# A change to a kernel

A Trainium2 kernel in raw Bass. Each change is traced through the code before it is run; then its result is given, and at the end why.

## The inputs

From the reference program:

~~~python
kernel_name = 'mk_macaron_d2_jaxref_r8_fb8bf7'
~~~

The reference program's inputs, by name, type and shape:

~~~text
L0_attn_x: float32 [1, 2048, 128]
L0_attn_qkv_w: float32 [384, 128]
L0_attn_qkv_b: float32 [384]
L0_attn_proj_w: float32 [128, 128]
L0_attn_proj_b: float32 [128]
L0_ffn_gate_w: float32 [8, 128]
L0_ffn_w1: float32 [8, 128, 128]
L0_ffn_b1: float32 [8, 128]
L0_ffn_w2: float32 [8, 128, 128]
L0_ffn_b2: float32 [8, 128]
L0_ffn_w3: float32 [8, 128, 128]
L0_ffn_b3: float32 [8, 128]
L0_ffn_sw1: float32 [256, 128]
L0_ffn_sw2: float32 [256, 128]
L0_ffn_sw3: float32 [128, 256]
L1_attn_q_w: float32 [128, 128]
L1_attn_q_b: float32 [128]
L1_attn_k_w: float32 [128, 128]
L1_attn_k_b: float32 [128]
L1_attn_v_w: float32 [128, 128]
L1_attn_v_b: float32 [128]
L1_attn_o_w: float32 [128, 128]
L1_attn_o_b: float32 [128]
L1_attn_ln1_w: float32 [128]
L1_attn_ln1_b: float32 [128]
L1_attn_ln2_w: float32 [128]
L1_attn_ln2_b: float32 [128]
L1_attn_dec_w: float32 [128, 16]
L1_attn_dec_b: float32 [16]
L1_attn_f1_w: float32 [128, 512]
L1_attn_f1_b: float32 [512]
L1_attn_f2_w: float32 [512, 128]
L1_attn_f2_b: float32 [128]
L1_ffn_w_router: float32 [128, 8]
L1_ffn_w1: float32 [8, 128, 256]
L1_ffn_w3: float32 [8, 128, 256]
L1_ffn_w2: float32 [8, 256, 128]
L1_ffn_sw1: float32 [128, 256]
L1_ffn_sw3: float32 [128, 256]
L1_ffn_sw2: float32 [256, 128]
~~~

## The kernel

This version passes the check below. Parts that the changes do not touch are left out, as marked.

~~~python
import concourse.bass as bass
from concourse import mybir
from contextlib import ExitStack
F32 = mybir.dt.float32
BF16 = mybir.dt.bfloat16
ALU = mybir.AluOpType
ACT = mybir.ActivationFunctionType
AX = mybir.AxisListType
P = 128
D = 128
T = 2048
TILES = T // P
CHUNK = 512
# ... lines 14 to 21 left out
HD = D // H
# ... lines 23 to 36 left out
    def __init__(self, engine, sem, before=0):
        self.engine, self.sem, self.before, self.count = engine, sem, before, 0
# ... lines 39 to 44 left out
        self.nc, self.stack, self.calls = nc, stack, 0
        self.in_use, self.cleared, self.free = [], [], []
    def sb(self, name, shape, dt=F32, stack=None):
        return (stack or self.stack).enter_context(self.nc.sbuf_tensor(name, shape, dt))
    def sem(self, name):
        handle = self.free.pop() if self.free else self.stack.enter_context(self.nc.semaphore(f"{name}_{self.calls}"))
        self.in_use.append(handle)
        return handle
# ... lines 53 to 159 left out
def layer_norm(m, src, dst, scale=None, bias=None):
# ... lines 161 to 164 left out
    with ExitStack() as stack:
# ... lines 166 to 177 left out
        def _(dve):
# ... lines 179 to 185 left out
            for c in range(CHUNKS):
# ... lines 187 to 189 left out
                nc.vector.tensor_scalar(var[:, t], total2[:, t], 1.0 / D, LN_EPS, ALU.mult, ALU.add).then_inc(var_ready, 1)
# ... lines 191 to 208 left out
        def _(act):
# ... lines 210 to 212 left out
            for c in range(CHUNKS):
# ... lines 214 to 217 left out
                else:
                    nc.scalar.activation(out, m.ps[:, c, :], ACT.Identity, bias=bias, scale=scale).then_inc(stored, 1)
            act.wait_ge(stored, CHUNKS)
class Prepare:
# ... lines 222 to 270 left out
        step = Chain(dve, self.s_norm_steps, c * self.STEPS_NORM)
# ... lines 272 to 276 left out
    def variances(self, dve, c):
        nc = self.m.nc
        step = Chain(dve, self.s_norm_steps, c * self.STEPS_NORM + 2)
        dve.wait_ge(self.s_squared, c + 1)
        step(nc.vector.reduce_sum(self.total2[:, :], self.square[:, :, :], AX.X))
        nc.vector.tensor_scalar(self.var[:, :], self.total2[:, :], 1.0 / D, LN_EPS, ALU.mult, ALU.add)\
# ... lines 283 to 292 left out
        step = Chain(dve, self.s_route_steps, c * self.route_steps())
# ... lines 294 to 302 left out
        step = Chain(dve, self.s_route_steps, c * self.route_steps() + 1)
# ... lines 304 to 312 left out
    def rank_gates(self, dve, c):
        nc, m = self.m.nc, self.m
        step = Chain(dve, self.s_route_steps, c * self.route_steps() + 6)
# ... lines 316 to 319 left out
        step(nc.vector.tensor_tensor(self.outranked[:, :, :, :], self.higher[:, :, :, :], self.tied[:, :, :, :], ALU.add))
# ... lines 321 to 325 left out
        step = Chain(dve, self.s_route_steps, c * self.route_steps() + 11)
# ... lines 327 to 387 left out
def moe0(m):
# ... lines 389 to 397 left out
    with ExitStack() as stack:
# ... lines 399 to 484 left out
        def _(act):
            prep.squares(act, 0)
            prep.store_xT(act, 0)
            def chunk(c, more):
# ... lines 489 to 491 left out
                for e in range(E):
# ... lines 493 to 495 left out
                    nc.scalar.activation(hid[:, e % 2, :], m.ps[:, HB, :], ACT.Silu, bias=m.b1[:, e:e + 1])\
# ... lines 497 to 500 left out
                    nc.scalar.activation(x3b[:, e % 2, :], m.ps[:, TB, :], ACT.Identity, bias=m.b3[:, e:e + 1])\
# ... lines 502 to 510 left out
        def _(dve):
# ... lines 512 to 519 left out
            def chunk(c, more):
# ... lines 521 to 533 left out
                def product(e):
# ... lines 535 to 538 left out
                    nc.vector.scalar_tensor_tensor(out=prod[:, e % 2, :], in0=m.ps[:, YB, :], scalar=m.b2[:, e:e + 1],
                                                   in1=x3m[:, e % 2, :], op0=ALU.add, op1=ALU.mult).then_inc(prod_ready, 1)
# ... lines 541 to 545 left out
                for e in range(E):
# ... lines 547 to 551 left out
                    if e == 1:
                        dve.wait_ge(prod_ready, c * E + 1)
                        dve.wait_ge(sh_out, c + 1)
                        nc.vector.tensor_tensor(acc[:, 0, :], m.ps[:, ZB, :], prod[:, 0, :], ALU.add).then_inc(first_sum, 1)
# ... lines 556 to 574 left out
                nc.vector.scalar_tensor_tensor(out=x_t, in0=m.ps[:, HB, :], scalar=0.5, in1=x_t,
                                               op0=ALU.mult, op1=ALU.add).then_inc(x_updated, 1)
# ... lines 577 to 580 left out
        def _(pool):
            prep.rstds(pool, 0)
            prep.exps(pool, 0)
            def chunk(c, more):
                for e in range(1, E):
# ... lines 586 to 590 left out
                    nc.gpsimd.tensor_tensor(acc[:, e % 2, :], acc[:, (e - 1) % 2, :], prod[:, e % 2, :], ALU.add)\
# ... lines 592 to 599 left out
def moe1(m):
# ... lines 601 to 606 left out
    with ExitStack() as stack:
# ... lines 608 to 668 left out
        def _(dve):
# ... lines 670 to 676 left out
            def chunk(c, more):
                x_t = m.X[:, bass.ts(c, TPC), :]
                cw = m.cw[:, bass.ts(c, TPC), :]
                def add(e):
# ... lines 681 to 683 left out
                    for j in range(TPC):
                        last = nc.vector.scalar_tensor_tensor(out=x_t[:, j, :], in0=m.ps[:, YB[e % 2], j * P:(j + 1) * P],
                                                              scalar=cw[:, j, e:e + 1], in1=x_t[:, j, :],
                                                              op0=ALU.mult, op1=ALU.add)
                    last.then_inc(y_used, 1)
                for e in range(NE):
# ... lines 690 to 696 left out
                    if e >= 1:
                        add(e - 1)
# ... lines 699 to 713 left out
                add(NE - 1)
# ... lines 715 to 724 left out
def softmax_attention(m, w):
# ... lines 726 to 732 left out
    proj, f32_ready, hi_ready, steps = m.sem("proj"), m.sem("f32_ready"), m.sem("hi_ready"), m.sem("part_steps")
# ... lines 734 to 737 left out
    with ExitStack() as stack:
# ... lines 739 to 743 left out
        def _(pe):
            for n, (s, c) in enumerate(jobs):
                if n >= 2:
                    pe.wait_ge(hi_ready, n - 1)
                nc.tensor.matmul(m.ps[:, n % 2, :], m.qkvT[:, s, :], m.xT[:, c * CHUNK:(c + 1) * CHUNK],
                                 start=True, stop=True).then_inc(proj, 1)
# ... lines 750 to 756 left out
        def _(act):
            for n, (s, c) in enumerate(jobs):
                act.wait_ge(proj, n + 1)
                if n >= 2:
                    act.wait_ge(parts_ready, n - 1)
                nc.scalar.activation(full[:, n % 2, :], m.ps[:, n % 2, :], ACT.Identity, bias=m.qk_bias[:, s:s + 1],
# ... lines 763 to 768 left out
        def _(dve):
            step = Chain(dve, steps)
            nc.vector.memset(values[:, :, :, :, HD:VC], 1.0).then_inc(ones_set, 1)
            for n, (s, c) in enumerate(jobs):
# ... lines 773 to 780 left out
                if n % 2 == 1:
                    dve.wait_ge(v_ready, c + 1)
                    for j in range(TPC):
                        nc.vector.tensor_tensor(
                            values[:, :, c * TPC + j, :, 0:HD],
                            m.ps[:, 2 + c, j * P:(j + 1) * P].rearrange("p (g h e) -> p g h e", h=GH, e=HD),
                            m.v_bias[:, :].rearrange("p (g h e) -> p g h e", h=GH, e=HD), ALU.add).then_inc(v_stored, 1)
# ... lines 788 to 811 left out
    with ExitStack() as stack:
# ... lines 813 to 1001 left out
        def _(act):
# ... lines 1003 to 1018 left out
            low = 64
            nc.scalar.activation(k2[low:ROWS_M, :, :], own_row[low:ROWS_M, :].unsqueeze(2).to_broadcast([ROWS_M - low, GH, T]),
# ... lines 1021 to 1049 left out
                nc.vector.tensor_tensor(neg_rest[:, 1, :, :], neg_rest[:, 0, :, :], out[:, :, :, 1], ALU.subtract)\
                    .then_inc(max_steps, 1)
                dve.wait_ge(max_steps, u * 6 + 5)
                nc.vector.tensor_copy(out[:, :, :, 2], neg_rest[:, 1, :, :]).then_inc(max_steps, 1)
                dve.wait_ge(max_steps, u * 6 + 6)
                if not first:
                    dve.wait_ge(max_loaded, DMAS_M * u)
                nc.vector.transpose(neg_turned[:, :, :].rearrange("p j t -> p t j"), neg_part[:, :, :]).then_inc(max_turned, 1)
                dve.wait_ge(max_turned, u + 1)
            dve.wait_ge(fixed, 1)
            maxima(0, True)
            with dve.Fori(1, UNITS) as u:
                maxima(u)
    m.stage()
    out_turned, inv_ready, att_ready, att_turned = m.sem("out_turned"), m.sem("inv_ready"), m.sem("att_ready"), m.sem("att_turned")
    attT_ready, projected, bias_added, x_updated = m.sem("attT_ready"), m.sem("projected"), m.sem("bias_added"), m.sem("x_updated")
    with ExitStack() as stack:
        inv = m.sb("inv_den", [P, TPC, GH], stack=stack)
        att = m.sb("att", [P, TILES, D], stack=stack)
        attT = m.sb("attT", [P, T], stack=stack)
        xb = m.sb("xb", [P, 2, TPC, D], stack=stack)
        block = stack.enter_context(nc.Block())
        @block.tensor
        def _(pe):
            for qc in range(CHUNKS):
                for g in range(GROUPS):
                    n = qc * GROUPS + g
                    if n >= 2:
                        pe.wait_ge(att_ready, n - 1)
                    for j in range(TPC):
                        last = nc.tensor.transpose(m.ps[:, n % 2, j * P:(j + 1) * P],
                                                   outs[:, g * CHUNKS + qc, j * P:(j + 1) * P], m.ident[:, :])
                    last.then_inc(out_turned, 1)
                pe.wait_ge(att_ready, (qc + 1) * GROUPS)
                for j in range(TPC):
                    last = nc.tensor.transpose(m.ps[:, 2 + qc % 2, j * P:(j + 1) * P], att[:, qc * TPC + j, :], m.ident[:, :])
                last.then_inc(att_turned, 1)
                pe.wait_ge(attT_ready, qc + 1)
                if qc >= 2:
                    pe.wait_ge(bias_added, qc - 1)
                for j in range(TPC):
                    t = qc * TPC + j
                    last = nc.tensor.matmul(m.ps[:, 4 + qc % 2, j * P:(j + 1) * P], attT[:, t * P:(t + 1) * P],
                                            m.projT[:, 0, :], start=True, stop=True)
                last.then_inc(projected, 1)
        @block.scalar
        def _(act):
            for qc in range(CHUNKS):
                act.wait_ge(att_turned, qc + 1)
                nc.scalar.activation(attT[:, qc * CHUNK:(qc + 1) * CHUNK], m.ps[:, 2 + qc % 2, :], ACT.Copy)\
                    .then_inc(attT_ready, 1)
        @block.vector
        def _(dve):
            for qc in range(CHUNKS):
                for g in range(GROUPS):
                    n = qc * GROUPS + g
                    dve.wait_ge(out_turned, n + 1)
                    turned = m.ps[:, n % 2, :].rearrange("p (t h r) -> p t h r", h=GH, r=32)
                    if n >= 1:
                        dve.wait_ge(att_ready, n)
                    nc.vector.reciprocal(inv[:, :, :], turned[:, :, :, HD]).then_inc(inv_ready, 1)
                    dve.wait_ge(inv_ready, n + 1)
                    dst = att[:, qc * TPC:(qc + 1) * TPC, g * GH * HD:(g + 1) * GH * HD].rearrange("p t (h e) -> p t h e", e=HD)
                    nc.vector.tensor_tensor(dst, turned[:, :, :, 0:HD],
                                            inv[:, :, :].unsqueeze(3).to_broadcast([P, TPC, GH, HD]), ALU.mult)\
                        .then_inc(att_ready, 1)
                dve.wait_ge(projected, qc + 1)
                x_t = m.X[:, qc * TPC:(qc + 1) * TPC, :]
                nc.vector.tensor_tensor(xb[:, qc % 2, :, :], m.ps[:, 4 + qc % 2, :].rearrange("p (t d) -> p t d", d=D),
                                        m.proj_bias[:, :].unsqueeze(1).to_broadcast([P, TPC, D]), ALU.add).then_inc(bias_added, 1)
                dve.wait_ge(bias_added, qc + 1)
                nc.vector.tensor_tensor(x_t, x_t, xb[:, qc % 2, :, :], ALU.add).then_inc(x_updated, 1)
    att_stack.close()
    kv_stack.close()
def decay_attention(m):
    nc = m.nc
    tag = m.stage()
    proj, clipped, exped = m.sem("proj"), m.sem("clipped"), m.sem("exped")
    steps, feat_ready = m.sem("feat_steps"), m.sem("feat_ready")
    with ExitStack() as outer:
        phi = m.sb("phi" + tag, [P, 2, T], stack=outer)
# ... lines 1131 to 1136 stand in the diff
            sig = m.sb("sig" + tag, [P, CHUNK], stack=stack)
            jobs = [(s, c) for c in range(CHUNKS) for s in range(3)]
            weights = [m.q_w, m.k_w, m.dec_rep]
            block = stack.enter_context(nc.Block())
            @block.tensor
            def _(pe):
                for n, (s, c) in enumerate(jobs):
                    if n >= 4:
                        pe.wait_ge(feat_ready, n - 3)
                    nc.tensor.matmul(m.ps[:, n % 4, :], weights[s][:, :], m.xT[:, c * CHUNK:(c + 1) * CHUNK],
                                     start=True, stop=True).then_inc(proj, 1)
            @block.scalar
# ... lines 1149 to 1157 stand in the diff
                        if n >= 2:
                            act.wait_ge(feat_ready, n - 1)
                        nc.scalar.activation(elow[:, n % 2, :], m.ps[:, n % 4, :], ACT.Exp, bias=m.neg_dec_b[:, 0:1],
                                             scale=-1.0).then_inc(exped, 1)
            @block.vector
            def _(dve):
                step = Chain(dve, steps)
                for n, (s, c) in enumerate(jobs):
                    t = slice(c * CHUNK, (c + 1) * CHUNK)
                    bank = m.ps[:, n % 4, :]
                    if s < 2:
# ... lines 1169 to 1176 stand in the diff
                    else:
                        dve.wait_ge(exped, n + 1)
                        step(nc.vector.tensor_scalar(one_plus[:, :], elow[:, n % 2, :], 1.0, None, ALU.add))
                        step(nc.vector.reciprocal(sig[:, :], one_plus[:, :]))
                        nc.vector.tensor_scalar(lam[:, t], sig[:, :], LAM_MIN, None, ALU.max).then_inc(feat_ready, 1)
                        dve.wait_ge(feat_ready, n + 1)
        m.stage()
        v_ready, kv_ready, fwd_ready, bwd_ready = m.sem("v_ready"), m.sem("kv_ready"), m.sem("fwd_ready"), m.sem("bwd_ready")
        both_ready, qs_ready, summed, num_done = m.sem("both_ready"), m.sem("qs_ready"), m.sem("summed"), m.sem("num_done")
        edge, steps2, attT_ready, o_ready, ob_ready, x_ready = (m.sem("edge"), m.sem("steps"), m.sem("attT_ready"),
                                                                 m.sem("o_ready"), m.sem("ob_ready"), m.sem("x_ready"))
        with ExitStack() as stack:
            kv = m.sb("kv" + tag, [P, 2, T], stack=stack)
            fwd = m.sb("fwd" + tag, [P, 2, T], stack=stack)
            bwd = m.sb("bwd" + tag, [P, 2, T], stack=stack)
            both = fwd
            qs = m.sb("qs" + tag, [P, 2, T], stack=stack)
            den = m.sb("den" + tag, [P, 2, CHUNK], stack=stack)
            attT = m.sb("attT" + tag, [P, T], stack=stack)
            ob = m.sb("ob" + tag, [P, 2, TPC, D], stack=stack)
            block = stack.enter_context(nc.Block())
            def weigh(dve, v):
                dve.wait_ge(both_ready, v + 1)
                if v >= 2:
                    dve.wait_ge(summed, v - 1)
                nc.vector.tensor_tensor(qs[:, v % 2, :], phi[:, 0, :], both[:, v % 2, :], ALU.mult).then_inc(qs_ready, 1)
            @block.tensor
            def _(pe):
                def values_of(v):
                    for c in range(CHUNKS):
                        if v >= 1:
                            pe.wait_ge(kv_ready, (v - 1) * CHUNKS + c + 1)
# ... lines 1209 to 1217 stand in the diff
                    for c in range(CHUNKS):
                        if v < HD:
                            last = nc.tensor.matmul(m.ps[:, c, :], m.pick[:, v, :], qs[:, v % 2, c * CHUNK:(c + 1) * CHUNK],
                                                    start=(v == 0), stop=(v == HD - 1))
                        else:
                            last = nc.tensor.matmul(m.ps[:, 4 + c, :], m.same_head[:, :], qs[:, v % 2, c * CHUNK:(c + 1) * CHUNK],
                                                    start=True, stop=True)
                    last.then_inc(summed, 1)
                for c in range(CHUNKS):
                    pe.wait_ge(attT_ready, c + 1)
                    for j in range(TPC):
                        t = c * TPC + j
                        last = nc.tensor.matmul(m.ps[:, c, j * P:(j + 1) * P], attT[:, t * P:(t + 1) * P], m.o_w[:, :],
                                                start=True, stop=True)
                    last.then_inc(o_ready, 1)
            @block.vector
            def _(dve):
                step = Chain(dve, steps2)
                nc.vector.memset(bwd[:, 0, T - 1:T], 0.0).then_inc(edge, 1)
                nc.vector.memset(bwd[:, 1, T - 1:T], 0.0).then_inc(edge, 1)
                for v in range(VC):
                    if v < HD:
                        for c in range(CHUNKS):
                            t = slice(c * CHUNK, (c + 1) * CHUNK)
                            dve.wait_ge(v_ready, v * CHUNKS + c + 1)
                            nc.vector.scalar_tensor_tensor(out=kv[:, v % 2, t], in0=m.ps[:, 4 + c, :], scalar=m.v1_bias[:, v:v + 1],
                                                           in1=phi[:, 1, t], op0=ALU.add, op1=ALU.mult).then_inc(kv_ready, 1)
                        dve.wait_ge(kv_ready, (v + 1) * CHUNKS)
                        src = kv[:, v % 2, :]
                    else:
                        src = phi[:, 1, :]
                    if v >= 2:
                        dve.wait_ge(qs_ready, v - 1)
                    nc.vector.tensor_tensor_scan(fwd[:, v % 2, :], lam[:, :], src, 0.0, ALU.mult, ALU.add).then_inc(fwd_ready, 1)
                    nc.vector.tensor_tensor_scan(bwd[:, v % 2, 0:T - 1][:, ::-1], src[:, 1:T][:, ::-1], lam[:, 1:T][:, ::-1],
                                                 0.0, ALU.add, ALU.mult).then_inc(bwd_ready, 1)
                    if v >= 1:
                        weigh(dve, v - 1)
                weigh(dve, VC - 1)
                for c in range(CHUNKS):
                    t = slice(c * CHUNK, (c + 1) * CHUNK)
                    dve.wait_ge(summed, VC)
                    step(nc.vector.tensor_scalar(den[:, 0, :], m.ps[:, 4 + c, :], DEN_EPS, None, ALU.max))
                    step(nc.vector.reciprocal(den[:, 1, :], den[:, 0, :]))
                    nc.vector.tensor_tensor(attT[:, t], m.ps[:, c, :], den[:, 1, :], ALU.mult).then_inc(attT_ready, 1)
                    dve.wait_ge(attT_ready, c + 1)
                for c in range(CHUNKS):
                    dve.wait_ge(o_ready, c + 1)
                    if c >= 2:
                        dve.wait_ge(x_ready, c - 1)
                    nc.vector.tensor_tensor(ob[:, c % 2, :, :], m.ps[:, c, :].rearrange("p (t d) -> p t d", d=D),
                                            m.o_bias[:, :].unsqueeze(1).to_broadcast([P, TPC, D]), ALU.add).then_inc(ob_ready, 1)
                    dve.wait_ge(ob_ready, c + 1)
                    x_t = m.xn[:, c * TPC:(c + 1) * TPC, :]
                    nc.vector.tensor_tensor(x_t, x_t, ob[:, c % 2, :, :], ALU.add).then_inc(x_ready, 1)
            @block.gpsimd
            def _(pool):
                pool.wait_ge(edge, 2)
                for v in range(VC):
                    pool.wait_ge(fwd_ready, v + 1)
                    pool.wait_ge(bwd_ready, v + 1)
                    nc.gpsimd.tensor_tensor(both[:, v % 2, :], fwd[:, v % 2, :], bwd[:, v % 2, :], ALU.add).then_inc(both_ready, 1)
def gelu_ffn(m):
    nc = m.nc
    tag = m.stage()
    a_ready, hid_ready, y_ready, res_ready, yb_ready, x_ready = (m.sem("a_ready"), m.sem("hid_ready"), m.sem("y_ready"),
                                                                 m.sem("res_ready"), m.sem("yb_ready"), m.sem("x_ready"))
    with ExitStack() as stack:
        hid = m.sb("fhid" + tag, [P, 2, FFN, CHUNK], stack=stack)
        res = m.sb("fres" + tag, [P, 2, TPC, D], stack=stack)
        yb = m.sb("fyb" + tag, [P, 2, TPC, D], stack=stack)
        block = stack.enter_context(nc.Block())
        @block.tensor
        def _(pe):
            def up(c):
                for i in range(FFN):
                    if c >= 1:
                        pe.wait_ge(hid_ready, (c - 1) * FFN + i + 1)
                    nc.tensor.matmul(m.ps[:, i, :], m.f1_w[:, i * P:(i + 1) * P], m.xT[:, c * CHUNK:(c + 1) * CHUNK],
                                     start=True, stop=True).then_inc(a_ready, 1)
# ... lines 1298 to 1310 left out
        def _(act):
            for c in range(CHUNKS):
                for i in range(FFN):
# ... lines 1314 to 1316 left out
                    nc.scalar.activation(hid[:, c % 2, i, :], m.ps[:, i, :], ACT.Gelu, bias=m.f1_b[:, i:i + 1]).then_inc(hid_ready, 1)
        @block.vector
        def _(dve):
            for c in range(CHUNKS):
# ... lines 1321 to 1323 left out
                nc.vector.tensor_tensor(res[:, c % 2, :, :], m.X[:, t, :], m.xn[:, t, :], ALU.add).then_inc(res_ready, 1)
                dve.wait_ge(y_ready, c + 1)
                nc.vector.tensor_tensor(yb[:, c % 2, :, :], m.ps[:, 4 + c % 2, :].rearrange("p (t d) -> p t d", d=D),
                                        m.f2_bias[:, :].unsqueeze(1).to_broadcast([P, TPC, D]), ALU.add).then_inc(yb_ready, 1)
                dve.wait_ge(yb_ready, c + 1)
                dve.wait_ge(res_ready, c + 1)
                nc.vector.tensor_tensor(m.X[:, t, :], res[:, c % 2, :, :], yb[:, c % 2, :, :], ALU.add).then_inc(x_ready, 1)
# ... lines 1331 to 1339 left out
def macaron(nc: bass.Bass, w, out):
    with ExitStack() as stack:
        m = Machine(nc, stack)
        m.ps = stack.enter_context(nc.psum_tensor("ps", [P, 8, CHUNK], F32))
# ... lines 1344 to 1372 left out
        m.qk1_bias = m.biasT[:, ends[4]:ends[4] + 2]
# ... lines 1374 to 1426 left out
def derive_biases(m):
# ... lines 1428 to 1430 left out
    with ExitStack() as stack:
# ... lines 1432 to 1435 left out
        def _(dve):
# ... lines 1437 to 1443 left out
            step(nc.vector.tensor_reduce(m.neg_dec_b[:, :], own_dec[:, :], axis=AX.X, op=ALU.add, negate=True))
# ... lines 1445 to 1467 left out
~~~

## The check

Each version is built for the chip and then run in the instruction-level simulator with its race detector on. The run must end, and the outputs must be finite and agree with the reference within bounds. A version can fail by a data race, a semaphore race, a deadlock, NaN or inf, wrong values, a read of memory that it has not written, or a refusal by the build. The simulator fills memory that was never written with NaN and refuses most reads of bytes that still belong to an earlier tile. The race detector takes semaphore waits and drains, with what follows from them, as order. Queue order serves between TensorE's matmuls and transposes, except in the row-tile case below; on another engine it does not order a compute instruction's write after an earlier compute instruction's read, whatever the distance. It also counts as data races, when nothing orders them, two engines on one PSUM bank and 32-partition quadrant, reads included; two matmuls from different row tiles of one tiling mode into one bank and quadrant; and two Pool instructions in which different Q7 cores both read or both write the same 16 partitions, the cores being counted from each operand's start partition. A wait on an engine's compute instruction covers its earlier compute instructions. Most reads of SBUF or PSUM bytes last written under another tensor's name are refused, padding included.

## Change 1, to the kernel above

~~~diff
--- before.py
+++ after.py
@@ -1131,6 +1131,7 @@
         lam = m.sb("lam" + tag, [P, T], stack=outer)
         with ExitStack() as stack:
             low = m.sb("low" + tag, [P, 2, CHUNK], stack=stack)
+            relu_ready = m.sem("relu_ready")
             high = m.sb("high" + tag, [P, 2, CHUNK], stack=stack)
             elow = m.sb("elow" + tag, [P, 2, CHUNK], stack=stack)
             one_plus = m.sb("one_plus" + tag, [P, CHUNK], stack=stack)
@@ -1149,9 +1150,12 @@
             def _(act):
                 for n, (s, c) in enumerate(jobs):
                     if s < 2:
-                        act.wait_ge(clipped, 2 * c + s + 1)
+                        act.wait_ge(proj, n + 1)
                         if n >= 2:
                             act.wait_ge(feat_ready, n - 1)
+                        nc.scalar.activation(high[:, n % 2, :], m.ps[:, n % 4, :], ACT.Relu, bias=m.qk1_bias[:, s:s + 1])\
+                            .then_inc(relu_ready, 1)
+                        act.wait_ge(clipped, 2 * c + s + 1)
                         nc.scalar.activation(elow[:, n % 2, :], low[:, n % 2, :], ACT.Exp).then_inc(exped, 1)
                     else:
                         act.wait_ge(proj, n + 1)
@@ -1169,8 +1173,8 @@
                         dve.wait_ge(proj, n + 1)
                         nc.vector.tensor_scalar(low[:, n % 2, :], bank, m.qk1_bias[:, s:s + 1], 0.0, ALU.add, ALU.min)\
                             .then_inc(clipped, 1)
-                        step(nc.vector.tensor_scalar(high[:, n % 2, :], bank, m.qk1_bias[:, s:s + 1], 0.0, ALU.add, ALU.max))
                         dve.wait_ge(exped, n + 1)
+                        dve.wait_ge(relu_ready, 2 * c + s + 1)
                         nc.vector.tensor_tensor(phi[:, s, t], high[:, n % 2, :], elow[:, n % 2, :], ALU.add)\
                             .then_inc(feat_ready, 1)
                         dve.wait_ge(feat_ready, n + 1)
@@ -1209,9 +1213,10 @@
                         nc.tensor.matmul(m.ps[:, 4 + c, :], m.v_rep[:, v, :], m.xT[:, c * CHUNK:(c + 1) * CHUNK],
                                          start=True, stop=True).then_inc(v_ready, 1)
                 values_of(0)
+                values_of(1)
                 for v in range(VC):
-                    if v + 1 < HD:
-                        values_of(v + 1)
+                    if v + 2 < HD:
+                        values_of(v + 2)
                     pe.wait_ge(qs_ready, v + 1)
                     if v == HD:
                         pe.wait_ge(kv_ready, HD * CHUNKS)
~~~

### Trace

1. The hunks in order.
 - Hunk 1 takes a semaphore `relu_ready` inside the inner `ExitStack`; `high` keeps its shape [P, 2, CHUNK].
 - Hunk 2 (scalar queue, s < 2) waits on `proj`, then `feat_ready`, runs a Relu from `m.ps[:, n % 4, :]` into `high[:, n % 2, :]` and increments `relu_ready`; the wait on `clipped` moves after it.
 - Hunk 3 (vector queue) drops the `step(...)` that wrote `high` and adds `dve.wait_ge(relu_ready, 2 * c + s + 1)`.
 - Hunk 4 (tensor queue) issues `values_of(1)` before the loop and `values_of(v + 2)` inside it, over banks 4 to 7, `v_ready` and `kv_ready`.

2. Counts of `relu_ready`. Jobs run (0,0), (1,0), (2,0), (0,1) and so on. The increments come at n = 0, 1, 3, 4, ..., and job (s, c) is the (2c+s+1)th of them: n=0 gives 1, n=1 gives 2, n=3 gives 3, n=10 (s=1, c=3) gives 8. Only the scalar queue raises it, in order, so the counts meet the wait exactly.

3. Who writes `high` before it is read? The add into `phi[:, s, t]` waits `exped` n+1 and `relu_ready` 2c+s+1, so the Relu of job n has completed. Slot reuse: the Relu at n=3 writes slot 1 after `feat_ready` >= 2, which means job 1's add has finished reading slot 1. At n=4, `feat_ready` >= 3 covers job 2, hence also job 0 and its slot. At n=10 the wait is 9, covering job 8. The buffer is ordered in both directions. Bias and function are legal: a [P, 1] SBUF pointer, an fp32 PSUM input, an SBUF output. relu(x + bias) equals the removed add-then-max.

4. Does the removed `step` leave a count behind? `step` is a `Chain` over `feat_steps`, and its constructor holds its own `count`; the remaining uses sit in the s == 2 branch. The body of the call is left out, but the printed uses give no absolute value that included the removed one.

5. The PSUM bank of a job, question: which accesses of bank n % 4 can overlap? Writer: the matmul of job n, then `proj` n+1. Vector: `dve.wait_ge(proj, n + 1)`, then the `tensor_scalar` that reads `bank` into `low` and increments `clipped`. Scalar: `act.wait_ge(proj, n + 1)`, for n >= 2 `act.wait_ge(feat_ready, n - 1)`, then the Relu reading `m.ps[:, n % 4, :]`.
 At n=0 both queues are released by `proj` = 1 and both read bank 0, all 128 partitions. The scalar's `clipped` wait stands after the Relu, and the vector's `relu_ready` wait stands after its `low` read. Nothing makes either read precede the other.
 At n=4 (s=1, c=1), both need `proj` >= 5; the scalar also needs `feat_ready` >= 3, which concerns job 2, not the `low` read of job 4. Bank 0 is open to both again. At n=10, bank 2 likewise.
 The earlier order had the scalar wait for `clipped` and then read only `low` from SBUF, so the bank had a single reader.
 The Trainium skill's PSUM page says ScalarE and VectorE reading one bank and quadrant together raises a collision, reads against reads included. The check counts it as a data race.

6. Refill of the bank: PE at n+4 waits `feat_ready` n+1, which follows the add of job n, which follows both `relu_ready` and `exped`. The matmul is ordered after both reads, so only the pair in step 5 is open.

7. Hunk 4, could it deadlock? `values_of(1)` waits `kv_ready` c+1, raised by vector v=0 after `v_ready` c+1, which `values_of(0)` supplies. At loop v=0, `values_of(2)` waits `kv_ready` 5 to 8, which are vector v=1; before it, vector v=0 needs only its scans. For middle v, `values_of(v + 2)` needs the products of v+1. The vector's way there includes `weigh(v-1)`, which waits `both_ready` v and `summed` v-2; PE has already raised `summed` to v. There is no cycle. At the last trips `v + 2 < HD` stops the calls with values 0 to HD-1 all issued once.

8. Banks 4+c under hunk 4: each rewrite for v waits `kv_ready` (v-1)*CHUNKS + c + 1, so the read of that bank for v-1 is complete. At v == HD the `kv_ready` wait for HD*CHUNKS still guards `same_head`. This part stays ordered.

9. Weighing: the only fault found is the pair in step 5. It needs no rare timing, since both reads hang on the same `proj` count with no edge between them, on the first job and on every s < 2 job. The look-ahead and the new buffer accesses are ordered. The forecast is a data race on PSUM bank n % 4 between the scalar Relu and the vector clip, met at n=0.

Verdict before the run: it fails with a data race (chance of passing: 4 in 100).

### Result

The version failed with a data race.

~~~text
PsumBankConflict: PSUM bank conflict (core 0): Activation READ(ps) and the earlier DVE READ(ps) both use PSUM bank 0, partitions 0-31, and nothing orders them: the earlier instruction is DVE instruction #1536 and engine Activation is only synchronized with DVE instructions through #1535.
Prior Instruction I-12321 : DVE TensorScalarPtr wait:S[norm_steps_3]>=1 out=[dt.float32@low_12_set:[[1024, 128], [1, 512]]] in=[dt.float32@ps_set:[[4096, 128], [1, 512]], dt.float32@biasT_set+30:[[36, 128], [1, 1]], 0] op0=AluOpType.add reverse0=False op1=AluOpType.min reverse1=False apply_transpose=False is_tensor_scalar_addr=False is_scalar_tensor_tensor=False is_tensor_tensor_scan=False negate_second_output=False  update:S[route_steps_3]++1
Current Instruction I-12269 : ACT Activation wait:S[norm_steps_3]>=1 out=[dt.float32@high_12_set:[[1024, 128], [1, 512]]] in=[dt.float32@ps_set:[[4096, 128], [1, 512]], dt.float32@biasT_set+30:[[36, 128], [1, 1]], 1, 0] func=ActivationFunctionType.Relu  update:S[ident_ready_1]++1
~~~

## Trying a fix

Step 5 found this: the message's Activation is the Relu into `high`, DVE #1536 the clip into `low`, both reading bank 0. The scalar queue is ordered only through #1535. Ordering the reads is one repair; waiting on `clipped` before the Relu does so without another semaphore.

~~~diff
--- before.py
+++ after.py
@@ -1154,7 +1154,7 @@
                         if n >= 2:
                             act.wait_ge(feat_ready, n - 1)
+                        act.wait_ge(clipped, 2 * c + s + 1)
                         nc.scalar.activation(high[:, n % 2, :], m.ps[:, n % 4, :], ACT.Relu, bias=m.qk1_bias[:, s:s + 1])\
                             .then_inc(relu_ready, 1)
-                        act.wait_ge(clipped, 2 * c + s + 1)
                         nc.scalar.activation(elow[:, n % 2, :], low[:, n % 2, :], ACT.Exp).then_inc(exped, 1)
                     else:
~~~

The count 2c+s+1 on `clipped` now puts every Relu after the clip of its own job. The clip needs nothing from that Relu, so no cycle arises, and the refill still follows both reads through `feat_ready`. The remaining risk is a second fault in the look-ahead of `values_of`, but its bank reuse waits on `kv_ready`, and `kv` reuse still follows the old scans through `both_ready`. A pass is expected. Chance of passing: 93 in 100.

The patched version passed the check.

The pass confirms that ordering the Relu after the clip closes the conflict, and the check found no second fault; the patched version was not run on a chip. The patch cures the fault and keeps the Relu on the scalar queue. It gives up the overlap of the Relu with the clip of its own job, and leaves the `proj` wait before it redundant. Hunk 4 passed together with the rest.

## Why change 1 failed

The deciding rule is in the message and in the Trainium skill's PSUM page: two engines on one bank and quadrant collide, reads against reads included. A shared wait on the matmul gives the two readers no order between themselves.

The starting kernel had both reads of `bank` on the vector queue. That page measured ScalarE-read with VectorE-read raising the error on every execute when the streams overlapped, with mostly wrong data. A chip would therefore be harmed whenever these reads overlap, which is likely here.

The trace in hindsight. Step 5 decided it: it put both reads on bank 0 at n=0, released by `proj` = 1, with each later wait placed too late to order them.

Recounted: `relu_ready` reaches 8 at n=10, the `feat_ready` wait there is 9, and `values_of(2)` waits for `kv_ready` 5 to 8. The counts in steps 2, 3 and 7 hold.

Step 4 rested partly on the left-out body of `Chain`. The patched version still lacks that `step` call and still has the tensor-queue look-ahead, so its pass bears out steps 4, 7 and 8 for the simulator.

To carry over. When work on a PSUM operand moves from one engine to another, check whether any other engine still reads or writes the same bank and quadrant, and whether waits, directly or through other engines, order the two accesses; a shared wait on the producing matmul does not order two readers.
